# A change to a kernel

A Trainium2 kernel in raw Bass for eight cores. Each change is traced through the code before it is run; then its result is given, and at the end why.

## The inputs

From the reference program:

~~~python
kernel_name = 'mk_sandwich_d1_jaxref_1024_27425e'
def setup_inputs(seed: int = 0):
    np.random.seed(seed)
    _w = jnp.asarray
    def _L0_attn_setup():
        import jax, jax.numpy as jnp
        import numpy as np
        NUM_HEADS = 16
        WINDOW = 256
        def _sliding_window_attn(x, wq, wk, wv, wo):
            B, S, D = x.shape
            H, W = (NUM_HEADS, WINDOW)
            Dh = D // H
            nb = S // W
            def proj(w):
                y = (x @ w.T).reshape(B, nb, W, H, Dh)
                return y.transpose(0, 3, 1, 2, 4)
            q = proj(wq)
            k = proj(wk)
            v = proj(wv)
            zpad = jnp.zeros((B, H, 1, W, Dh), dtype=x.dtype)
            kpad = jnp.concatenate([zpad, k], axis=2)
            vpad = jnp.concatenate([zpad, v], axis=2)
            k2 = jnp.concatenate([kpad[:, :, :-1], kpad[:, :, 1:]], axis=3)
            v2 = jnp.concatenate([vpad[:, :, :-1], vpad[:, :, 1:]], axis=3)
            scores = jnp.einsum('bhjqd,bhjkd->bhjqk', q, k2) / jnp.sqrt(jnp.asarray(Dh, dtype=x.dtype))
            qi = jnp.arange(W)[:, None]
            ki = jnp.arange(2 * W)[None, :]
            band = (ki >= qi + 1) & (ki <= qi + W)
            kpos_ok = (jnp.arange(nb)[:, None, None] - 1) * W + ki[None] >= 0
            mask = band[None] & kpos_ok
            neg = jnp.finfo(scores.dtype).min
            scores = jnp.where(mask[None, None], scores, neg)
            attn = jax.nn.softmax(scores, axis=-1)
            out = jnp.einsum('bhjqk,bhjkd->bhjqd', attn, v2)
            out = out.transpose(0, 2, 3, 1, 4).reshape(B, S, D)
            return out @ wo.T
        key = jax.random.key(seed)
        k1, k2, k3, k4, k5 = jax.random.split(key, 5)
        B, S, D = (2, 4096, 1024)
        scale = 0.02
        return {'x': jax.random.normal(k1, (B, S, D), dtype=jnp.float32), 'wq': jax.random.normal(k2, (D, D), dtype=jnp.float32) * scale, 'wk': jax.random.normal(k3, (D, D), dtype=jnp.float32) * scale, 'wv': jax.random.normal(k4, (D, D), dtype=jnp.float32) * scale, 'wo': jax.random.normal(k5, (D, D), dtype=jnp.float32) * scale}
    _L0_attn_in = _L0_attn_setup()
    def _L0_ffn_setup():
        import jax, jax.numpy as jnp
        import numpy as np
        INPUT_SIZE = 1024
        OUTPUT_SIZE = 1024
        key = jax.random.key(seed)
        kx, kt, kp, ktn, kpn = jax.random.split(key, 5)
        x = jax.random.normal(kx, (8, 2048, INPUT_SIZE), dtype=jnp.float32)
        theta = jax.random.normal(kt, (INPUT_SIZE, OUTPUT_SIZE), dtype=jnp.float32) * 0.02
        phi = jax.random.normal(kp, (INPUT_SIZE, OUTPUT_SIZE), dtype=jnp.float32) * 0.02
        theta_noise = jax.random.normal(ktn, (INPUT_SIZE, OUTPUT_SIZE), dtype=jnp.float32) * 0.01
        phi_noise = jax.random.normal(kpn, (INPUT_SIZE, OUTPUT_SIZE), dtype=jnp.float32) * 0.01
        return {'x': x, 'theta': theta, 'phi': phi, 'theta_noise': theta_noise, 'phi_noise': phi_noise}
    _L0_ffn_in = _L0_ffn_setup()
    _d = {
        "L0_attn_x": _L0_attn_in["x"],
        "L0_attn_wq": _L0_attn_in["wq"],
        "L0_attn_wk": _L0_attn_in["wk"],
        "L0_attn_wv": _L0_attn_in["wv"],
        "L0_attn_wo": _L0_attn_in["wo"],
        "L0_ffn_theta": _L0_ffn_in["theta"],
        "L0_ffn_phi": _L0_ffn_in["phi"],
        "L0_ffn_theta_noise": _L0_ffn_in["theta_noise"],
        "L0_ffn_phi_noise": _L0_ffn_in["phi_noise"],
    }
    _x0 = _d["L0_attn_x"]
    _d["L0_attn_x"] = jax.random.normal(jax.random.fold_in(jax.random.key(seed), 1), (16, 2048, 1024), dtype=_x0.dtype)
    del _x0
    return _d
~~~

## The kernel

This version passes the check below. Parts that the changes do not touch are left out, as marked.

~~~python
import contextlib
import numpy as np
import ml_dtypes
import concourse.bass as bass
import concourse.mybir as mybir
from concourse.bass_utils import run_bass_kernel_spmd
F32 = mybir.dt.float32
BF16 = mybir.dt.bfloat16
AF = mybir.ActivationFunctionType
ALU = mybir.AluOpType
AX = mybir.AxisListType
D = 1024
DH = 64
W = 256
KC = 8
# ... lines 16 to 23 left out
class Prog:
# ... lines 25 to 28 left out
    def wait(self, *toks):
        for tok in toks:
            if tok is None:
                continue
            ctr, val = tok
            if self.seen.get(ctr, 0) < val:
                self.seen[ctr] = val
                self.ops.append((None, ctr.sem, val))
    def do(self, fn):
        self.ops.append((fn, None, 0))
    def inc(self, fn):
        self.ctr.v += 1
        self.ops.append((fn, self.ctr.sem, 1))
        return (self.ctr, self.ctr.v)
# ... lines 43 to 46 left out
    def turn(self, ctr, out, in_):
# ... lines 48 to 50 left out
    def emit(self, eng):
        for fn, sem, n in self.ops:
            if fn is None:
                eng.wait_ge(sem, n)
            elif sem is None:
# ... lines 56 to 58 left out
def build_nc(seqs=2, nblk=8):
    NB = seqs * nblk
# ... lines 61 to 64 left out
    w_d = [nc.dram_tensor(n, [D, D], F32, kind="ExternalInput").ap()
           for n in ["wkT", "wqT", "wvT", "woT"]]
    tr_d = [[nc.dram_tensor(n, [D, D], F32, kind="ExternalInput").ap() for n in p]
# ... lines 68 to 72 left out
    trig_d = nc.dram_tensor("trig", [2, 2, 128, KC * D], BF16).ap()
    sums_d = nc.dram_tensor("sums", [2, 2, 128, 8192], BF16).ap()
    with contextlib.ExitStack() as ctx:
        E = ctx.enter_context
        wreg = [E(nc.sbuf_tensor(f"wreg{i}", [128, 16384], BF16)) for i in range(4)]
        x_sb = E(nc.sbuf_tensor("x_sb", [128, 2048], F32))
        xth = E(nc.sbuf_tensor("xth", [128, 2048], BF16))
        xtl = E(nc.sbuf_tensor("xtl", [128, 2048], BF16))
        q_sb = E(nc.sbuf_tensor("q_sb", [128, 2048], F32))
        k_sb = E(nc.sbuf_tensor("k_sb", [128, 4096], F32))
        v_sb = E(nc.sbuf_tensor("v_sb", [128, 4096], F32))
        p_sb = E(nc.sbuf_tensor("p_sb", [128, 1536], F32))
        pt_sb = E(nc.sbuf_tensor("pt_sb", [128, 1536], F32))
        aoh = E(nc.sbuf_tensor("aoh", [128, 2048], BF16))
        aol = E(nc.sbuf_tensor("aol", [128, 2048], BF16))
        o_sb = E(nc.sbuf_tensor("o_sb", [128, 1024], F32))
        r_sb = E(nc.sbuf_tensor("r_sb", [128, 2048], F32))
        xnh = E(nc.sbuf_tensor("xnh", [128, 2048], BF16))
        mask = E(nc.sbuf_tensor("mask_s", [128, 256], F32))
        eye = E(nc.sbuf_tensor("eye_s", [128, 128], F32))
# ... lines 93 to 99 stand in the diff
        c_const = new("d_const")
        c_x = [new(f"d_x{i}") for i in range(2)]
        c_xt = [new(f"d_xt{i}") for i in range(2)]
        c_w = [new(f"d_w{i}") for i in range(6)]
# ... lines 104 to 108 left out
        c_cs = [new(f"d_cs{i}") for i in range(2)]
        c_res = [new(f"d_res{i}") for i in range(2)]
        c_y = [new(f"d_y{i}") for i in range(2)]
        c_ws = [new(f"d_ws{i}") for i in range(2)]
# ... lines 113 to 127 stand in the diff
                r0 = blk * W + tt * 128
                tok["x", tt] = sp.dma(c_x[tt], x_sb[:, tt * 1024:(tt + 1) * 1024], src[r0:r0 + 128, :])
        load_x(x_d, 0)
        sp.dma(c_const, cst[:], cst_d)
        sp.dma(c_const, eye[:], eye_d)
        t_const = sp.dma(c_const, mask[:], mask_d)
        ac.wait(t_const)
        ac.inc(lambda e: e.activation(stats[:, 220:221], eye[:, 0:1], AF.Copy))
        def ln_stats(src, base, i, waits):
            dv.wait(*waits)
            for h in range(2):
                o = base + i * 12 + h * 6
                t = dv.inc(lambda e, o=o, h=h: e.bn_stats(
                    stats[:, o:o + 6], src[:, h * 512:(h + 1) * 512]))
            return t
        def ln_rstd(base, n, t):
# ... lines 144 to 152 left out
            po.wait(t, t_const)
# ... lines 154 to 161 left out
        def ln_x(split=True):
# ... lines 163 to 170 left out
            def high(i):
                hi = xnh[:, i * 1024:(i + 1) * 1024]
                ac.wait(*tok["xn", i], tok.get("xt_done"))
                tok["xn", i] = (ac.inc(lambda e: e.activation(hi, halves[i], AF.Copy)),)
            def low(i):
                hi = xnh[:, i * 1024:(i + 1) * 1024]
                lo = x_sb[:].bitcast(BF16)[:, i * 2048:i * 2048 + 1024]
                th = tok["xn", i][0]
                dv.wait(th)
                tl = dv.inc(lambda e: e.scalar_tensor_tensor(
                    lo, halves[i], 1.0, hi, op0=ALU.mult, op1=ALU.subtract))
                tok["xn", i] = (th, tl)
            parts = [lambda: stat(0), lambda: stat(1), rstd, lambda: app(0), lambda: app(1)]
# ... lines 184 to 188 left out
        def xt_fill(f, waits):
            dsth, dstl = xts[0]
            b = TB[f % 2]
            pe.wait(*tok["xn", 0], *tok["xn", 1], t_const, *bfree[b])
            t = None
            for i in range(4):
                kc, tt = 2 * f + i // 2, i % 2
                t = pe.inc(lambda e, i=i, kc=kc, tt=tt, b=b: e.transpose(
                    bank[b][:, i * 128:(i + 1) * 128],
                    x_sb[:, tt * 1024 + kc * 128:tt * 1024 + (kc + 1) * 128], eye[:]))
            dh = dsth[:, f * 512:(f + 1) * 512]
            dl = dstl[:, f * 512:(f + 1) * 512]
            ac.wait(t, *waits)
            th = ac.inc(lambda e, b=b: e.activation(dh, bank[b][:], AF.Copy))
            dv.wait(th, *waits)
            tl = dv.inc(lambda e, b=b: e.scalar_tensor_tensor(
                dl, bank[b][:], 1.0, dh, op0=ALU.mult, op1=ALU.subtract))
            bfree[b] = (tl,)
            tok["xt", 0, f] = (th, tl)
            tok["xt_pe"] = t
# ... lines 209 to 216 left out
        def xt_first():
            dsth, dstl = xts[0]
            done = [None] * 4
# ... lines 220 to 226 left out
            for f in range(4):
                dh, dl = dsth[:, f * 512:(f + 1) * 512], dstl[:, f * 512:(f + 1) * 512]
                ac.wait(done[f])
                th = ac.inc(lambda e, f=f, dh=dh: e.activation(dh, bank[4 + f][:], AF.Copy))
                dv.wait(th)
                tl = dv.inc(lambda e, f=f, dh=dh, dl=dl: e.scalar_tensor_tensor(
                    dl, bank[4 + f][:], 1.0, dh, op0=ALU.mult, op1=ALU.subtract))
                bfree[4 + f] = (tl,)
                tok["xt", 0, f] = (th, tl)
            tok["xt_pe"] = done[3]
        def xt_rows(par, waits):
            xlo = x_sb[:].bitcast(BF16)
            sp.wait(*waits, *tok["xn", 0], *tok["xn", 1])
            for tt in range(2):
                for dst, src in zip(xts[par], (xnh[:, tt * 1024:(tt + 1) * 1024],
                                               xlo[:, tt * 2048:tt * 2048 + 1024])):
                    out = dst.rearrange("p (k t) -> p k t", t=256)[:, :, tt * 128:(tt + 1) * 128]
                    t = sp.turn(c_xt[par], out, src)
            for f in range(4):
                tok["xt", par, f] = (t,)
            tok["xt_done"] = t
# ... lines 248 to 277 stand in the diff
                sc = 1.0
# ... lines 279 to 347 stand in the diff
                t = ln_stats(o_sb[:], LN_O, 0, [te])
                st["t"] = ln_rstd(LN_O, 1, t)
            def app():
                tn = ln_apply(o_sb[:], o_sb[:], LN_O, 0, st["t"])
                r = r_sb[:, tt * 1024:(tt + 1) * 1024]
                po.wait(tn, tok["r"])
                ta = po.inc(lambda e: e.tensor_tensor(r, r, o_sb[:], ALU.add))
                tok["o_free"] = ta
                r0 = g * W + tt * 128
                sp.wait(ta)
                tok["x2"] = sp.dma(c_x2, x2_d[r0:r0 + 128, :], r)
            return [stat, app]
        def tiles(g, qs):
            return (range(2 - qs, 3) if g % nblk == 0 else range(3))
        def unit(e, qs):
            return (2 * e + qs) * 384
        def scores(g, hp, qs):
# ... lines 365 to 372 stand in the diff
            if not j0 and g % 2 == 1:
                pieces.append((0, 384, 0, qs * 128))
            else:
                if not j0:
                    pieces.append((0, k0, (g - 1) % 2, qs * 128))
                pieces.append((max(k0, c0), 384, g % 2, max(k0, c0) - k0))
            t = None
            for n, (a, b, buf, tk) in enumerate(pieces):
                for e2 in range(2):
                    lq = q_sb[64 * e2:64 * e2 + 64, hp * 256 + qs * 128:hp * 256 + qs * 128 + 128]
                    o = hp * 512 + buf * 256 + tk
                    rk = k_sb[64 * e2:64 * e2 + 64, o:o + b - a]
                    t = pe.inc(lambda e, sb=sbk[e2], a=a, b=b, lq=lq, rk=rk: e.matmul(
                        bank[sb][:, a:b], lq, rk, start=True, stop=True))
# ... lines 387 to 391 left out
            for e2 in range(2):
                pu = p_sb[:, unit(e2, qs) + c0:unit(e2, qs) + c1]
                sc = bank[sbk[e2]][:, c0:c1]
# ... lines 395 to 403 left out
                ac.wait(tm, tok.get(("t", qs)))
# ... lines 405 to 410 left out
            po.wait(texp, tr)
# ... lines 412 to 415 left out
        def transposes(g, hp, qs):
            ps = tiles(g, qs)
            c0 = ps[0] * 128
            for e2 in range(2):
                u = unit(e2, qs)
                b = TB[e2]
                pe.wait(tok["p", e2, qs], *bfree[b])
                t = None
                for p in ps:
                    t = pe.inc(lambda e, p=p, u=u, b=b: e.transpose(
                        bank[b][:, p * 128:(p + 1) * 128], p_sb[:, u + p * 128:u + (p + 1) * 128], eye[:]))
                tok["t", qs] = t
                dst, src = pt_sb[:, u + c0:u + 384], bank[b][:, c0:384]
                if e2 == 0:
                    ac.wait(t, tok.get("av_last"))
                    te = ac.inc(lambda e, dst=dst, src=src: e.activation(dst, src, AF.Copy))
                else:
                    dv.wait(t, tok.get("av_last"))
                    te = dv.inc(lambda e, dst=dst, src=src: e.tensor_copy(dst, src))
                bfree[b] = (te,)
# ... lines 436 to 442 stand in the diff
            t = None
            both = (0, 256)
            plan = [(cv, 256, 768, both), (cv + 1024, 640, 768, (128, 256))]
            if not j0:
                plan = [(pv + 1024, 128, 640, both), plan[0], (pv, 0, 128, (0, 128)), plan[1]]
            for n, (vo, a, z, (q0, q1)) in enumerate(plan):
                for e2 in range(2):
                    lv = v_sb[:, vo + (2 * hp + e2) * DH:vo + (2 * hp + e2 + 1) * DH]
                    base = e2 * 768
                    if q1 - q0 == 256:
                        rp = pt_sb[:, base + a:base + z].rearrange("p (a b) -> p a b", b=256)[:, :, 0:128]
                        out = bank[b][64 * e2:64 * e2 + 64, h0:h0 + 256].rearrange("p (a b) -> p a b", b=128)
                    else:
                        rp = pt_sb[:, base + a:base + z]
                        out = bank[b][64 * e2:64 * e2 + 64, h0 + q0:h0 + q1]
                    t = pe.inc(lambda e, lv=lv, rp=rp, out=out, s=(n == 0), z2=(n == len(plan) - 1):
# ... lines 459 to 479 stand in the diff
            tok["wl", which, c] = sp.dma(ctr, stage.rearrange("p (a d) -> p a d", d=D), src)
        def tile_load(which, kc, stage, ctr):
            src = w_d[which][kc * 128:(kc + 1) * 128, :]
            tok["wl", which, kc // 2] = tok["wlt", kc] = sp.dma(ctr, stage, src)
        def tile_hi(which, kc, stage, waits=()):
            dh = wreg[which][:, kc * 1024:(kc + 1) * 1024]
            ac.wait(*waits)
            th = ac.inc(lambda e: e.activation(dh, stage, AF.Copy))
            tok["wh", which, kc // 2] = tok["wth", which, kc] = th
        def tile_lo(which, kc, stage):
            dh = wreg[which][:, kc * 1024:(kc + 1) * 1024]
            dl = wreg[which][:, 8192 + kc * 1024:8192 + (kc + 1) * 1024]
            th = tok["wth", which, kc]
            dv.wait(th)
            tl = dv.inc(lambda e: e.scalar_tensor_tensor(
                dl, stage, 1.0, dh, op0=ALU.mult, op1=ALU.subtract))
            tok["wt2", which, kc] = tok["wc", which, kc // 2] = tok["w", which] = (th, tl)
        def weight_hi(which, c, stage, waits=()):
            dh = wreg[which][:, c * 2048:(c + 1) * 2048]
            ac.wait(tok["wl", which, c], *waits)
            tok["wh", which, c] = ac.inc(lambda e: e.activation(dh, stage, AF.Copy))
        def weight_lo(which, c, stage, waits=()):
            dh = wreg[which][:, c * 2048:(c + 1) * 2048]
            dl = wreg[which][:, 8192 + c * 2048:8192 + (c + 1) * 2048]
            th = tok["wh", which, c]
            dv.wait(tok["wl", which, c], th, *waits)
            tl = dv.inc(lambda e: e.scalar_tensor_tensor(
                dl, stage, 1.0, dh, op0=ALU.mult, op1=ALU.subtract))
            tok["wc", which, c] = tok["w", which] = (th, tl)
        def weight_pair(which, c, stage, waits=()):
            weight_hi(which, c, stage, waits)
            weight_lo(which, c, stage, waits)
        def first_kq(which):
            t = [None] * 8
            for kc in range(KC):
                th, tl = tok.get(("wt2", which, kc), tok["wc", which, kc // 2])
                xh = xth[:, kc * 256:(kc + 1) * 256]
                xl = xtl[:, kc * 256:(kc + 1) * 256]
                for lows in range(2):
                    pe.wait(*((tl,) if lows else (th, *tok["xt", 0, kc // 2])))
                    for m in range(8):
                        if kc == 0 and lows == 0:
                            pe.wait(*bfree[m])
                        terms = three(wh(which, kc, m * 128, 128), wl(which, kc, m * 128, 128), xh, xl)
                        for i in ((2,) if lows else (0, 1)):
                            a, r = terms[i]
                            f = lambda e, m=m, a=a, r=r, s=(kc == 0 and i == 0), z=(kc == 7 and i == 2): \
                                e.matmul(bank[m][:, 0:256], a, r, start=s, stop=z)
                            if kc == 7 and i == 2:
                                t[m] = pe.inc(f)
# ... lines 530 to 536 stand in the diff
            a, b = r_sb[:, 0:1024], r_sb[:, 1024:2048]
            return [lambda: trig_load(which, kc, c0, a, b), lambda: None, lambda: None,
                    lambda: trig_sum(which, a, b), lambda: trig_sin(which, a, b),
                    lambda: (trig_high(b), quarter_sums(a, b, 0)),
# ... lines 541 to 543 left out
        def trig_load(which, kc, c0, a, b):
            sp.wait(tok.get("x2"), tok.get("trig_free"), tok.get("wo_stage"))
            for n, dst in enumerate((a, b)):
                for i in range(2):
                    r0 = (kc + 4 * i) * 128
                    src = tr_d[which][n][r0:r0 + 128, :].rearrange("p (j c) -> p j c", j=2)[:, :, c0:c0 + 256]
# ... lines 550 to 558 left out
        def trig_sin(which, a, b):
            ac.wait(tok["trig_sum"], t_const)
# ... lines 561 to 565 left out
        def quarter_sums(a, b, n):
            q = lambda v, i, w=1: v[:, i * 256:(i + w) * 256]
            dv.wait(tok["trig_sin"], tok.get("quarters"))
# ... lines 569 to 578 left out
        def trig_high(v):
            ac.wait(tok["trig_sin"], tok.get("quarters"), tok.get("o_free"), tok.get("trig_st"))
            tok["trig_hi"] = ac.inc(lambda e: e.activation(obf[:, 0:1024], v, AF.Copy))
        def trig_low(v):
            th = tok["trig_hi"]
            dv.wait(th)
            tok["trig_lo"] = dv.inc(lambda e: e.scalar_tensor_tensor(
                obf[:, 1024:2048], v, 1.0, obf[:, 0:1024], op0=ALU.mult, op1=ALU.subtract))
        def trig_store(which, kc, c0):
            sp.wait(tok["trig_hi"], tok["trig_lo"])
            for n in range(2):
                for i in range(2):
                    o = (kc + 4 * i) * D
                    dst = trig_d[which, n, :, o:o + D].rearrange("p (j c) -> p j c", j=2)[:, :, c0:c0 + 256]
                    src = obf[:, n * 1024 + i * 512:n * 1024 + (i + 1) * 512].rearrange("p (j c) -> p j c", j=2)
                    tok["trig_st"] = sp.dma(c_ts, dst, src)
            tok["o_free"] = tok["trig_st"]
        def sums_store(which, kc, c0):
            tok["trig_free"] = tok["trig_lo"]
            sp.wait(tok["trig_hi"], tok["trig_lo"])
            for n in range(2):
                dst = sums_d[which, n].rearrange("p (q k) -> p q k", q=4)[:, :, kc * 512 + c0:kc * 512 + c0 + 256]
                src = obf[:, n * 1024:(n + 1) * 1024].rearrange("p (q c) -> p q c", q=4)
                tok["trig_st"] = sp.dma(c_ts, dst, src)
            tok["o_free"] = tok["trig_st"]
        def load_res(g):
            sp.wait(tok.get("x2"), tok.get("trig_free"), tok.get("wo_stage"))
# ... lines 606 to 610 left out
        sq, mg = f32v[:, 4096:6144], f32v[:, 6144:8192]
        def load_trig(waits):
            sp.wait(*waits)
            for r in range(2):
                for n in range(2):
                    tok["wt", r] = sp.dma(c_cs[r], wreg[r][:, n * 8192:(n + 1) * 8192], trig_d[r, n])
        def load_resid2(b):
            sp.wait(tok.get(("y", b % 2)))
            for tt in range(2):
                r0 = b * W + tt * 128
# ... lines 621 to 662 stand in the diff
                dv.wait(te)
                t = dv.inc(lambda e: e.tensor_add(m, m, sqh))
                ac.wait(t)
                st["t"] = ac.inc(lambda e: e.activation(m, m, AF.Sqrt))
            def stat():
                dv.wait(st["t"])
                o = LN_M[tt] + nh * 6
                st["t"] = dv.inc(lambda e: e.bn_stats(stats[:, o:o + 6], m))
                if fin:
                    st["t"] = ln_rstd(LN_M[tt], 1, st["t"])
            def app():
                row = tt * 1024
                dst = res[b % 2][:, row:row + 1024]
                both = mg[:, row:row + 1024]
                r0 = b * W + tt * 128
                for h in (1, 0):
                    mh, rh = both[:, h * 512:(h + 1) * 512], dst[:, h * 512:(h + 1) * 512]
                    tn = ln_apply(mh, mh, LN_M[tt], 0, st["t"])
                    q = (dv, po)[h]
                    q.wait(tn, tok["res", b % 2])
                    ta = q.inc(lambda e, rh=rh, mh=mh: e.tensor_tensor(rh, rh, mh, ALU.add))
                    tok["mg", tt, h] = ta
                for h in (0, 1):
                    sp.wait(tok["mg", tt, h])
                    tok["y", b % 2] = sp.dma(c_y[b % 2], y_d[r0:r0 + 128, h * 512:(h + 1) * 512],
                                             dst[:, h * 512:(h + 1) * 512])
            return [root, stat, app] if fin else [root, stat]
# ... lines 690 to 702 left out
        def load_sums(r, waits):
            sp.wait(*waits)
            for n in range(2):
                tok["ws", r] = sp.dma(c_ws[r], sums[r][n], sums_d[r, n])
        def rows_parts(b):
# ... lines 708 to 719 left out
            def diff(out, i0, i1, op, *waits):
                dv.wait(*waits)
# ... lines 722 to 728 left out
            def high(key, dst, src, *waits):
                ac.wait(*waits)
                st["h", key] = ac.inc(lambda e: e.activation(dst, src, AF.Copy))
            def low(key, dst, src, hi, *waits):
                dv.wait(st["h", key], *waits)
# ... lines 734 to 776 left out
        def wino(b):
            par = b % 2
            bk, st = {}, {}
            def product(r, name, xp, wp):
                first = (r, name) not in bk
                if first:
                    bk[r, name] = dense_bank()
                    pe.wait(*bfree[bk[r, name]])
# ... lines 785 to 787 left out
                pe.wait(tok["wx", par, kind, p], tok["wt", r])
# ... lines 789 to 806 left out
            def keep(r, name, n, t):
                ac.wait(t, tok.get(("hold", n)))
# ... lines 809 to 815 left out
            def square(r, tt, nh, src, t):
                dst = part(r, tt, nh)
                ac.wait(t, tok.get(("mg", tt, nh)))
                te = ac.inc(lambda e: e.activation(dst, src, AF.Square))
# ... lines 820 to 822 left out
            def total(r, name, n, tt, nh, t):
                dst, src = part(r, tt, nh), bank[bk[r, name]]
                dv.wait(t, st["keep", n], tok.get(("mg", tt, nh)))
                te = dv.inc(lambda e: e.tensor_tensor(dst, src[:], hold[n], ALU.add))
# ... lines 827 to 862 left out
        def run(steps, n):
            for _ in range(min(n, len(steps))):
                steps.pop(0)()
# ... lines 866 to 869 left out
        for kc, ctr in ((0, c_w[0]), (1, c_w[5])):
# ... lines 871 to 877 left out
        for kc in range(2):
# ... lines 879 to 888 left out
        if NB > 1:
            for f in ln_x(False):
                f()
        st_o = [(r_sb[:], c_w[4]), (v_sb[:, 2048:4096], c_w[5])]
        for c in range(2):
            weight_load(3, c, *st_o[c])
        for c in range(4):
# ... lines 896 to 913 stand in the diff
            return ([lambda: wo_tile(k0, False)]
                    + [lambda k=k: (wo_tile(k, True), wo_tile(k + 1, False)) for k in range(k0, k0 + 3)]
                    + [lambda: wo_tile(k0 + 3, True)])
        later += [lambda: None] * 5 + wo_parts(0)
        later += [lambda c=c: weight_load(3, c, *st_o[c % 2], tok["wc", 3, c - 2]) for c in (2, 3)]
        later += [lambda: None] * 4 + wo_parts(4)
        pend, done = [], 5
# ... lines 921 to 982 stand in the diff
                    elif g + 2 == NB:
                        load_x(x2_d, 0, [*gone, tok["x2"]])
                    elif NB > 1:
                        load_x(x2_d, 1, [*gone, tok["x2"]])
                if s == 2 and g > 0:
                    chunks = range((g - 1) * 16 // (NB - 2), min(g * 16 // (NB - 2), 16))
                    for i in chunks:
                        later += trig_chunk(i)
                    done = 5 if len(chunks) < 2 else 6
                if s == done:
                    while later:
                        later.pop(0)()
                    load_res(g)
                if s == (2 if last else done) and NB > 1:
                    later += ln_x()
                if s == 7 and g == NB - 2:
                    load_trig([tok["trig_st"], tok["kq", 0, g + 1, 7], tok["kq", 1, g + 1, 7]])
                if s == 1 and last:
                    sp.wait(tok["v", g, 1])
                    load_resid2(0)
                if s == 6 and last:
                    while later:
                        later.pop(0)()
# ... lines 1006 to 1014 stand in the diff
        load_sums(0, [tok["o_pe", NB - 1]])
# ... lines 1016 to 1032 stand in the diff
            for n, f in enumerate(wino(b)):
                f()
                if later:
                    later.pop(0)()
                if n > 0:
                    run(rows, 1)
        while later:
            later.pop(0)()
        sp.wait(tok["y", 0], tok.get(("y", 1)))
# ... lines 1042 to 1103 left out
~~~

## The check

Each version is built for the chip and then run in the instruction-level simulator with its race detector on. The run must end, and the outputs must be finite and agree with the reference within bounds. A version can fail by a data race, a semaphore race, a deadlock, NaN or inf, wrong values, a read of memory that it has not written, or a refusal by the build. The simulator fills memory that was never written with NaN and refuses most reads of bytes that still belong to an earlier tile.

## Change 1, to the kernel above

~~~diff
--- before.py
+++ after.py
@@ -93,7 +93,7 @@
         cst = E(nc.sbuf_tensor("cst_s", [128, 8], F32))
         stats = E(nc.sbuf_tensor("stats", [128, 224], F32))
         bank = [E(nc.psum_tensor(f"pb{i}", [128, 512], F32)) for i in range(8)]
-        DB, SB, TB, AB = (0, 1), (2, 3, 4), (5, 6), 7
+        SB, TB, AB = (2, 3, 4, 5), (6, 7), 7
         def new(name):
             return Ctr(E(nc.semaphore(name)))
         pe, dv, ac, po, sp = (Prog(new(n)) for n in ["s_pe", "s_dv", "s_ac", "s_po", "s_sp"])
@@ -113,15 +113,37 @@
         c_xw = [new(f"d_xw{i}") for i in range(4)]
         tok = {}
         bfree = {b: () for b in range(8)}
-        turn = {"d": 0, "s": 0, "banks": DB, "staged": True}
+        turn = {"d": 0, "h": 0, "staged": True}
         def wh(r, kc, c0, n):
             return wreg[r][:, kc * 1024 + c0:kc * 1024 + c0 + n]
         def wl(r, kc, c0, n):
             return wreg[r][:, 8192 + kc * 1024 + c0:8192 + kc * 1024 + c0 + n]
         def dense_bank():
-            b = turn["banks"][turn["d"] % len(turn["banks"])]
+            b = turn["d"] % 8
             turn["d"] += 1
             return b
+        def small_bank():
+            turn["h"] ^= 1
+            return turn["h"], bank[turn["h"]][:, 0:256]
+        def unit_steps(waits, pairs, done):
+            st = {}
+            def step(half):
+                if half == 0:
+                    st["b"] = small_bank()
+                    pe.wait(*waits(), *bfree[st["b"][0]])
+                key, out = st["b"]
+                t = None
+                for i in range(12 * half, 12 * half + 12):
+                    toks, a, r = pairs[i]
+                    pe.wait(*toks())
+                    f = lambda e, a=a, r=r, i=i: e.matmul(out, a, r, start=(i == 0), stop=(i == 23))
+                    if i == 23:
+                        t = pe.inc(f)
+                    else:
+                        pe.do(f)
+                if half == 1:
+                    bfree[key] = (done(out, t),)
+            return [lambda: step(0), lambda: step(1)]
         def load_x(src, blk, waits=()):
             sp.wait(*waits)
             for tt in range(2):
@@ -248,30 +270,14 @@
         def three(hi_a, lo_a, hi_b, lo_b):
             return [(hi_a, hi_b), (hi_a, lo_b), (lo_a, hi_b)]
         def kq_steps(g, m, which):
-            st = {}
-            def step(half):
-                if half == 0:
-                    st["b"] = dense_bank()
-                    pe.wait(*tok["w", which], *bfree[st["b"]])
-                b = st["b"]
-                t = None
-                for kc in range(4 * half, 4 * half + 4):
-                    pe.wait(*tok["xt", 0, kc // 2])
-                    xh = xth[:, kc * 256:(kc + 1) * 256]
-                    xl = xtl[:, kc * 256:(kc + 1) * 256]
-                    for i, (a, r) in enumerate(three(wh(which, kc, m * 128, 128),
-                                                     wl(which, kc, m * 128, 128), xh, xl)):
-                        f = lambda e, a=a, r=r, s=(kc == 0 and i == 0), z=(kc == 7 and i == 2): \
-                            e.matmul(bank[b][:, 0:256], a, r, start=s, stop=z)
-                        if kc == 7 and i == 2:
-                            t = pe.inc(f)
-                        else:
-                            pe.do(f)
-                if half == 1:
-                    kq_out(g, m, which, b, t)
-            return [lambda: step(0), lambda: step(1)]
-        def kq_out(g, m, which, b, t):
-            ac.wait(t, tok.get(("s", g - 1, m)))
+            pairs = []
+            for kc in range(KC):
+                xh, xl = (v[:, kc * 256:(kc + 1) * 256] for v in (xth, xtl))
+                pairs += [(lambda kc=kc: tok["xt", 0, kc // 2], a, r) for a, r in three(
+                    wh(which, kc, m * 128, 128), wl(which, kc, m * 128, 128), xh, xl)]
+            return unit_steps(lambda: tok["w", which], pairs, lambda out, t: kq_out(g, m, which, out, t))
+        def kq_out(g, m, which, src, t):
+            ac.wait(t, tok.get(("s", g - 1, m)), tok.get(("aside", g - 1)) if which == 0 and m < 2 else None)
             if which == 0:
                 o = m * 512 + (g % 2) * 256
                 dst = k_sb[:, o:o + 256]
@@ -279,69 +285,45 @@
             else:
                 dst = q_sb[:, m * 256:(m + 1) * 256]
                 sc = 0.125
-            te = ac.inc(lambda e: e.activation(dst, bank[b][:, 0:256], AF.Copy, scale=sc))
-            bfree[b] = (te,)
+            te = ac.inc(lambda e: e.activation(dst, src, AF.Copy, scale=sc))
             tok["kq", which, g, m] = te
+            return te
+        def tok_pairs(hi, lo, which, tt, n4, toks):
+            pairs = []
+            for kc in range(KC):
+                c = kc * 256 + tt * 128
+                pairs += [(lambda kc=kc: toks(kc), a, r) for a, r in three(
+                    hi[:, c:c + 128], lo[:, c:c + 128], wh(which, kc, n4 * 256, 256),
+                    wl(which, kc, n4 * 256, 256))]
+            return pairs
         def v_steps(g, nh):
-            st = {}
-            def step(k2):
-                if k2 == 0:
-                    st["b"] = (dense_bank(), dense_bank())
-                    pe.wait(*tok["w", 2], *bfree[st["b"][0]], *bfree[st["b"][1]])
-                pe.wait(*tok["xt", 0, k2])
-                last = [None, None]
-                for kc in (2 * k2, 2 * k2 + 1):
-                    for tt in range(2):
-                        b = st["b"][tt]
-                        xh = xth[:, kc * 256 + tt * 128:kc * 256 + (tt + 1) * 128]
-                        xl = xtl[:, kc * 256 + tt * 128:kc * 256 + (tt + 1) * 128]
-                        for i, (a, r) in enumerate(three(xh, xl, wh(2, kc, nh * 512, 512),
-                                                         wl(2, kc, nh * 512, 512))):
-                            f = lambda e, a=a, r=r, b=b, s=(kc == 0 and i == 0), \
-                                z=(kc == 7 and i == 2): e.matmul(bank[b][:], a, r, start=s, stop=z)
-                            if i == 2:
-                                last[tt] = pe.inc(f)
-                            else:
-                                pe.do(f)
-                tok["v_pe", k2] = last[1]
-                if k2 == 3:
-                    for tt in range(2):
-                        b = st["b"][tt]
-                        dst = v_sb[:, (g % 2) * 2048 + tt * 1024 + nh * 512:
-                                   (g % 2) * 2048 + tt * 1024 + (nh + 1) * 512]
-                        dv.wait(last[tt], tok.get(("av", g - 1, 4 * nh + 3)), tok.get("wo_hi"))
-                        te = dv.inc(lambda e, b=b, dst=dst: e.tensor_copy(dst, bank[b][:]))
-                        bfree[b] = (te,)
-                        tok["v", g, nh] = te
-            return [lambda k2=k2: step(k2) for k2 in range(4)]
-        def o_steps(g, tt, nh):
-            st = {}
-            def step(third):
-                if third == 0:
-                    st["b"] = dense_bank()
-                    pe.wait(*tok["w", 3], *tok["ao", g], *bfree[st["b"]])
-                b = st["b"]
-                pairs = []
-                for kc in range(KC):
-                    ah = aoh[:, kc * 256 + tt * 128:kc * 256 + (tt + 1) * 128]
-                    al = aol[:, kc * 256 + tt * 128:kc * 256 + (tt + 1) * 128]
-                    pairs += three(ah, al, wh(3, kc, nh * 512, 512), wl(3, kc, nh * 512, 512))
-                t = None
-                for i in range(8 * third, 8 * third + 8):
-                    a, r = pairs[i]
-                    f = lambda e, a=a, r=r, i=i: e.matmul(bank[b][:], a, r, start=(i == 0), stop=(i == 23))
-                    if i == 23:
-                        t = pe.inc(f)
-                    else:
-                        pe.do(f)
-                if third == 2:
-                    tok["o_pe", g] = t
-                    ac.wait(t, tok.get("o_free"))
-                    te = ac.inc(lambda e: e.activation(o_sb[:, nh * 512:(nh + 1) * 512], bank[b][:], AF.Copy))
-                    bfree[b] = (te,)
-                    if nh == 1:
-                        later.extend(ln_o(g, tt, te))
-            return [lambda k=k: step(k) for k in range(3)]
+            def done(tt, n4, out, t):
+                o = (g % 2) * 2048 + tt * 1024 + n4 * 256
+                ac.wait(t, tok.get(("av", g - 1, 4 * nh + 3)), *tok.get("wo_st", ()))
+                te = ac.inc(lambda e: e.activation(v_sb[:, o:o + 256], out, AF.Copy))
+                tok["v", g, nh], tok["v_pe"] = te, t
+                return te
+            steps = []
+            for tt in range(2):
+                for n4 in (2 * nh, 2 * nh + 1):
+                    steps += unit_steps(lambda: tok["w", 2],
+                                        tok_pairs(xth, xtl, 2, tt, n4, lambda kc: tok["xt", 0, kc // 2]),
+                                        lambda out, t, tt=tt, n4=n4: done(tt, n4, out, t))
+            return steps
+        def o_steps(g, tt):
+            def done(n4, out, t):
+                tok["o_pe", g] = t
+                ac.wait(t, tok.get("o_free"))
+                te = ac.inc(lambda e: e.activation(o_sb[:, n4 * 256:(n4 + 1) * 256], out, AF.Copy))
+                if n4 == 3:
+                    later.extend(ln_o(g, tt, te))
+                return te
+            steps = []
+            for n4 in range(4):
+                steps += unit_steps(lambda: (*tok["w", 3], *tok["ao", g], tok["aside", g]),
+                                    tok_pairs(aoh, aol, 3, tt, n4, lambda kc: ()),
+                                    lambda out, t, n4=n4: done(n4, out, t))
+            return steps
         def ln_o(g, tt, te):
             st = {"t": te}
             def stat():
@@ -365,8 +347,7 @@
             j0 = g % nblk == 0
             ps = tiles(g, qs)
             c0, c1 = ps[0] * 128, 384
-            sbk = [SB[(turn["s"] + e2) % 3] for e2 in range(2)]
-            turn["s"] += 2
+            sbk = SB[2 * qs:2 * qs + 2]
             pe.wait(tok["kq", 0, g, hp], tok["kq", 1, g, hp], *bfree[sbk[0]], *bfree[sbk[1]])
             pieces = []
             k0 = 256 - qs * 128
@@ -436,7 +417,7 @@
                 tok["pt", e2, qs] = te
         def attend(g, hp):
             j0 = g % nblk == 0
-            b, h0 = AB, (hp % 2) * 256
+            b, h0 = AB, 0
             pe.wait(*(tok["pt", e2, qs] for e2 in range(2) for qs in range(2)))
             pe.wait(tok["v", g, hp // 4], *bfree[b])
             pv, cv = ((g - 1) % 2) * 2048, (g % 2) * 2048
@@ -459,21 +440,29 @@
                                e.matmul(out, lv, rp, start=s, stop=z2))
             tok["av", g, hp] = t
             tok["av_last"] = t
-            if hp == 0:
-                return None
-            if hp == 1:
-                return lambda: attend_out(g, aoh[:, 0:512], aol[:, 0:512], bank[b][:])
-            cols = slice(hp * 256, (hp + 1) * 256)
-            return lambda: attend_out(g, aoh[:, cols], aol[:, cols], bank[b][:, h0:h0 + 256])
-        def attend_out(g, dh, dl, av):
+            if hp < 2:
+                o = ((g + 1) % 2) * 256
+                cols = slice(hp * 256, (hp + 1) * 256)
+                th, tl = (k_sb[:, m * 512 + o:m * 512 + o + 256].bitcast(BF16)[:, cols] for m in range(2))
+                attend_out(g, th, tl, bank[b][:, 0:256], tok["s", g, 1])
+            else:
+                cols = slice(hp * 256, (hp + 1) * 256)
+                attend_out(g, aoh[:, cols], aol[:, cols], bank[b][:, 0:256], tok.get(("o_pe", g - 1)))
+        def attend_out(g, dh, dl, av, gone):
             t = tok["av_last"]
-            ac.wait(t, tok.get(("o_pe", g - 1)))
+            ac.wait(t, gone)
             th = ac.inc(lambda e: e.activation(dh, av, AF.Copy))
-            dv.wait(t, th, tok.get(("o_pe", g - 1)))
+            dv.wait(t, th)
             tl = dv.inc(lambda e: e.scalar_tensor_tensor(
                 dl, av, 1.0, dh, op0=ALU.mult, op1=ALU.subtract))
             bfree[AB] = (th, tl)
             tok["ao", g] = (th, tl)
+        def from_aside(g):
+            o = ((g + 1) % 2) * 256
+            po.wait(*tok["ao", g], tok.get(("o_pe", g - 1)))
+            for m, dst in enumerate((aoh, aol)):
+                src = k_sb[:, m * 512 + o:m * 512 + o + 256].bitcast(BF16)
+                tok["aside", g] = po.inc(lambda e, dst=dst, src=src: e.tensor_copy(dst[:, 0:512], src))
         def weight_load(which, c, stage, ctr, waits=()):
             src = w_d[which][c * 256:(c + 1) * 256, :].rearrange("(a p) d -> p a d", p=128)
             sp.wait(*waits)
@@ -530,7 +519,7 @@
                             else:
                                 pe.do(f)
             for m in range(8):
-                kq_out(0, m, which, m, t[m])
+                bfree[m] = (kq_out(0, m, which, bank[m][:, 0:256], t[m]),)
         obf = o_sb[:].bitcast(BF16)
         def trig_chunk(i):
             which, kc, c0 = i // 8, i % 8 // 2, i % 2 * 256
@@ -621,42 +610,23 @@
                 tok["res", b % 2] = sp.dma(c_res[b % 2], res[b % 2][:, tt * 1024:(tt + 1) * 1024],
                                            x2_d[r0:r0 + 128, :])
         def f_steps(b, tt, nh, r):
-            st = {}
             fh, fl = xts[b % 2]
-            def step(third):
-                if third == 0:
-                    st["b"] = dense_bank()
-                    pe.wait(tok["wt", r], *bfree[st["b"]])
-                bk = st["b"]
-                pairs = []
-                for kc in range(KC):
-                    ah = fh[:, kc * 256 + tt * 128:kc * 256 + (tt + 1) * 128]
-                    al = fl[:, kc * 256 + tt * 128:kc * 256 + (tt + 1) * 128]
-                    pairs += three(ah, al, wh(r, kc, nh * 512, 512), wl(r, kc, nh * 512, 512))
-                t = None
-                for i in range(8 * third, 8 * third + 8):
-                    a, rr = pairs[i]
-                    pe.wait(*tok["xt", b % 2, i // 6])
-                    f = lambda e, a=a, rr=rr, i=i: e.matmul(bank[bk][:], a, rr, start=(i == 0), stop=(i == 23))
-                    if i == 23:
-                        t = pe.inc(f)
-                    else:
-                        pe.do(f)
-                if third == 2:
+            def done(n4, out, t):
+                o = tt * 1024 + n4 * 256
+                dst = (sq if r == 0 else mg)[:, o:o + 256]
+                tok["f_pe", b % 2] = t
+                ac.wait(t, tok.get(("mg", tt, nh)))
+                te = ac.inc(lambda e: e.activation(dst, out, AF.Square))
+                if r == 1 and n4 % 2 == 1:
                     o = tt * 1024 + nh * 512
-                    dst = (sq if r == 0 else mg)[:, o:o + 512]
-                    tok["f_pe", b % 2] = t
-                    ac.wait(t, tok.get(("mg", tt, nh)))
-                    te = ac.inc(lambda e: e.activation(dst, bank[bk][:], AF.Square))
-                    bfree[bk] = (te,)
-                    if r == 1:
-                        parts = ln_m(b, tt, nh, nh == 1, dst, sq[:, o:o + 512], te)
-                        if turn["staged"]:
-                            later.extend(parts)
-                        else:
-                            for f in parts:
-                                f()
-            return [lambda k=k: step(k) for k in range(3)]
+                    later.extend(ln_m(b, tt, nh, nh == 1, mg[:, o:o + 512], sq[:, o:o + 512], te))
+                return te
+            steps = []
+            for n4 in (2 * nh, 2 * nh + 1):
+                steps += unit_steps(lambda: (tok["wt", r],),
+                                    tok_pairs(fh, fl, r, tt, n4, lambda kc: tok["xt", b % 2, kc // 2]),
+                                    lambda out, t, n4=n4: done(n4, out, t))
+            return steps
         def ln_m(b, tt, nh, fin, m, sqh, te):
             st = {}
             def root():
@@ -896,18 +866,19 @@
             weight_pair(2, c, st_a[c][0], tok["w", 1])
         first_kq(1)
         steps = v_steps(0, 0)
+        run(steps, 4)
+        scores(0, 0, 0)
         run(steps, 2)
-        scores(0, 0, 0)
-        run(steps, 1)
         scores(0, 0, 1)
-        run(steps, 1)
+        run(steps, 2)
         later = []
         def wo_tile(kc, low):
             c, h = kc // 2, kc % 2
             stage = st_o[c % 2][0][:, h * 1024:(h + 1) * 1024]
             if low:
                 tile_lo(3, kc, stage)
-                tok["wo_hi"], tok["wo_stage"] = tok["w", 3]
+                tok["wo_st"] = tok["w", 3]
+                tok["wo_stage"] = tok["w", 3][1]
             else:
                 tile_hi(3, kc, stage, [tok["wl", 3, c], *(x for i in range(4) for x in tok["wc", 2, i])])
         def wo_parts(k0):
@@ -921,62 +892,53 @@
         for g in range(NB):
             last = g == NB - 1
             for s in range(HP):
-                dense = []
                 if s == 0:
                     dense = v_steps(g, 1)
-                    if g > 0:
-                        dense += o_steps(g - 1, 0, 0) + o_steps(g - 1, 0, 1)
+                    outs = o_steps(g - 1, 0) + o_steps(g - 1, 1) if g > 0 else []
+                    dense, outs = (dense + outs[:4], outs[4:]) if g > 0 else (dense[:6], dense[6:])
                     if not last:
                         nextkq = [f for m in range(8) for w in range(2) for f in kq_steps(g + 1, m, w)]
                     else:
                         pend = ffn(0)
-                elif s == 1 and g > 0:
-                    dense = o_steps(g - 1, 1, 0) + o_steps(g - 1, 1, 1)
+                elif s == 1:
+                    dense = outs
                 elif s < 7 and not last:
-                    n = (5 if s < 5 else 6) if g == 0 else (7 if s in (2, 6) else 6)
+                    n = 7 if s in (2, 6) else 6
                     dense, nextkq = nextkq[:n], nextkq[n:]
                 elif last:
                     n = -(-len(pend) // (8 - s))
                     dense, pend = pend[:n], pend[n:]
                 else:
                     dense = v_steps(g + 1, 0)
-                def fill(f):
-                    if s == 0 and g == 0 and NB > 1:
-                        xt_fill(f, [tok.get(("v_pe", f))])
-                def nxt(qs):
-                    if s < 7:
-                        scores(g, s + 1, qs)
-                    elif not last:
-                        scores(g + 1, 0, qs)
                 def go(n):
-                    if later:
-                        later.pop(0)()
+                    for k in (n - n // 2, n // 2):
+                        if later and (k or not n):
+                            later.pop(0)()
+                        run(dense, k)
+                        n = 1
+                n = len(dense)
+                transposes(g, s, 0)
+                go(n // 4)
+                if s == 1 and g == 0 and NB > 1:
                     run(dense, n)
-                per = {4: [1, 1, 1, 1, 0], 5: [1, 1, 1, 1, 1], 6: [1, 1, 1, 1, 2],
-                       7: [1, 2, 1, 1, 2]}.get(len(dense), [2, 2, 2, 2, 2])
-                if len(dense) == 4 and s in (2, 3, 4, 5, 6):
-                    per = [1, 1, 1, 0, 1]
-                transposes(g, s, 0)
-                go(per[0])
-                fill(0)
-                nxt(0)
-                go(per[1])
+                    xt_fill(0, [tok["v_pe"]])
+                    xt_fill(1, [tok["v_pe"]])
                 transposes(g, s, 1)
-                go(per[2])
-                fill(1)
-                nxt(1)
-                go(per[3])
-                fill(2)
-                fill(3)
+                go((n + 1) // 4)
+                if s == 1 and g == 0 and NB > 1:
+                    xt_fill(2, [tok["v_pe"]])
+                    xt_fill(3, [tok["v_pe"]])
+                if s < 7 or not last:
+                    for qs in range(2):
+                        scores(*((g, s + 1) if s < 7 else (g + 1, 0)), qs)
+                go((n + 2) // 4)
                 if s == 0 and g > 0:
-                    xt_rows(0, [tok["v", g, 1], tok["v_pe", 3]])
-                evict = attend(g, s)
-                if s > 1:
-                    evict()
-                go(per[4])
+                    xt_rows(0, [tok["v", g, 1], tok["v_pe"]])
+                attend(g, s)
+                go((n + 3) // 4)
                 if s == 1:
-                    evict()
-                if s == 0:
+                    from_aside(g)
+                if s == (0 if g > 0 else 1):
                     gone = [tok["xt_done"] if g > 0 else tok["xt_pe"]]
                     if g + 2 < NB:
                         load_x(x_d, g + 2, gone)
@@ -1006,9 +968,8 @@
                     next_rows(0)
         load_sums(1, [tok["av_last"]])
         steps = ffn(1)
-        run(steps, 3)
-        for n, f in enumerate(o_steps(NB - 1, 0, 0) + o_steps(NB - 1, 0, 1)
-                              + o_steps(NB - 1, 1, 0) + o_steps(NB - 1, 1, 1)):
+        run(steps, 4)
+        for f in o_steps(NB - 1, 0) + o_steps(NB - 1, 1):
             f()
             if later:
                 later.pop(0)()
@@ -1016,17 +977,15 @@
         while later:
             run(steps, 1)
             later.pop(0)()
-        turn["banks"] = DB + SB[:2]
         tok["wino", 0] = tok["wino", 1] = tok["o_pe", NB - 1]
         tok["s_rows"], tok["a_rows"] = (tok["x2"], tok["o_free"]), tok["xt_done"]
         rows = rows_parts(2)
-        run(steps, len(steps) - 17)
+        run(steps, len(steps) - 22)
         while steps:
             run(steps, 1)
             run(rows, 1)
             if later:
                 later.pop(0)()
-        turn["banks"] = tuple(range(8))
         for b in range(2, NB):
             load_resid2(b)
             rows = rows_parts(b + 1) if b + 1 < NB else []
~~~

### Trace

1. Hunks in order.
- Bank map: `SB=(2,3,4,5)`, `TB=(6,7)`, `AB=7`; dense units alternate banks 0 and 1.
- `small_bank` and `unit_steps`: a 24-matmul, 256-column unit cut into two halves.
- `kq_steps`/`kq_out`: same work through units, with an extra wait on `aside`.
- `v_steps`: four units, 8 steps, evicted by ScalarE instead of VectorE.
- `o_steps(g, tt)`: four units, 8 steps, into `o_sb`.
- `scores`: fixed banks per `qs`. `attend`: always columns 0:256 of bank 7; head pairs 0 and 1 go to a spare part of `k_sb`.
- `from_aside`: GpSimd copies into `aoh`/`aol`.
- `f_steps`, `first_kq`, `wo_st`: adapted.
- Main loop: new quotas, new `go`, moved `xt_fill`, `load_x`, `attend`. Tail: new counts.

2. Bank 7 is shared by `TB[1]` and `AB`. `transposes` waits `*bfree[b]` and leaves `bfree[b] = (te,)`; `attend` waits `*bfree[b]`, and `attend_out` leaves `(th, tl)`. Each PE writer therefore waits for the last reader. The reads by ScalarE and VectorE are chained by `dv.wait(t, th)`. No conflict appears here.

3. Banks 0 and 1: unit n takes bank 1, unit n+1 bank 0. `pe.wait(*waits(), *bfree[st["b"][0]])` in half 0 needs the eviction of unit n-2, and that unit's half 1 is already emitted since units run whole in list order. Closed. After `first_kq`, `bfree[m] = (kq_out(...),)` covers the initial users.

4. Does the aside area collide with K? For block g it is `m * 512 + ((g + 1) % 2) * 256`, i.e. heads pair m of block g-1. Its last readers are `scores(g, 0..1)`. `attend(g, 0)` comes after `scores(g, 1, qs)` in the same trip, and ScalarE waits `tok["s", g, 1]`; the line that sets it is left out. VectorE follows through `th`. Widths: 256 fp32 are 512 bf16, and `cols` is 0:256 or 256:512, inside. K of block g+1 lands there from s=2 onward, behind `tok.get(("aside", g - 1))` as seen from g+1. GpSimd touches only SBUF, which is legal.

5. `from_aside(g)` writes `aoh[:, 0:512]` with `po.wait(*tok["ao", g], tok.get(("o_pe", g - 1)))`. At s=1 it stands after the last `go`, so all sixteen output steps of g-1 are emitted and `o_pe` is final. For g=0 there are none. This closes.

6. Quotas. `nextkq` has 8*2*2 = 32 steps; s=2..6 take 7+6+6+6+7 = 32. `go(n//4)`, `(n+1)//4`, `(n+2)//4`, `(n+3)//4` add to n. At s=0, g>0, n=12: 9 steps are run before `xt_rows`, and v needs 8, so `tok["v_pe"]` is the last one. At g=0, s=1 the two remaining v steps run before `xt_fill(0)`, whose writers wait `tok["v_pe"]`. Both are sound.

7. `v_sb` upper half is the wo stage. `done` waits `*tok.get("wo_st", ())`, the pair (th, tl) of the last tile emitted; v of block 1 comes at s=7, after the drain at s=5. Closed.

8. `o_sb` is one buffer for both `tt`. Its eviction waits `ac.wait(t, tok.get("o_free"))`, a token read when the step is emitted. `tok["o_free"] = ta` is set in `app` of `ln_o`, which sits in `later`. Is `app` for tt=0 always emitted before the first eviction of tt=1?

9. Run g=1. `outs` = 8 + 8 steps; s=0 takes `outs[:4]` (tt=0, n4=0 and 1). At s=1 `dense` has 12 steps: indices 0-3 are tt=0, n4=2 and 3; 4-11 are tt=1. Every `go` gets 3, so k runs over (2, 1): pop, run 2, pop, run 1.
- First `go(3)`: indices 0, 1, then 2.
- Second `go(3)`: pop (older work, if any); run indices 3 and 4. Index 3 is half 1 of n4=3, so `later.extend(ln_o(g, tt, te))` appends `[stat, app]`. Index 4 is half 0 of tt=1, n4=0. Next pop: at best `stat`. Run index 5: half 1 of tt=1, n4=0, so `done(0, out, t)` is emitted.
- Third `go(3)`: the pop gives `app`, at the earliest.

10. So index 5 emits `activation(o_sb[:, 0:256], out, AF.Copy)` with an `o_free` older than tt=0's `app` (absent or from earlier work). `app` then emits `ln_apply(o_sb[:], o_sb[:], LN_O, 0, st["t"])`, which reads and rewrites all 1024 columns, and the GpSimd add reading `o_sb[:]`. `ln_apply` waits `st["t"]`, the statistics of tt=0, emitted before index 5.

11. Could another chain order them? The eviction waits PE's `t`, and PE waits for weights, `ao`, `aside` and `bfree` of bank 0 or 1, none of which includes tt=0's normalisation. In the other direction, the printed start of the apply is `po.wait(t, t_const)`; the rest of its body is left out, but it is passed no token of index 5. The x2 row's `po.wait(tn, tok["r"])` names none itself; what `tn` carries was not followed. The engines are independent, and nothing makes ScalarE's write of columns 0:256 wait for the normalisation's accesses. Even when `later` held older entries, first-in-first-out would only delay `app` more. This repeats for g=1..15.

12. The tail pops after every step: index 7 finishes tt=0, pop `stat`, index 8, pop `app`, index 9 evicts. With an empty queue that order holds; the fault is in the main loop alone.

13. Deadlock: the waits visited all name tokens emitted earlier, so no cycle was found. Block 0 runs no output steps, so nothing found above comes before g=1, s=1. The overwrite would also give wrong rows of x2, but the unordered pair on `o_sb[:, 0:256]` is met first and does not depend on the schedule. Forecast: a data race on `o_sb` between the eviction of tt=1, n4=0 and the layer-norm apply of tt=0.

Verdict before the run: it fails with a data race (chance of passing: 5 in 100).

### Result

The version failed with a data race.

~~~text
RaceCondition: Single-core race (core 0)
WRITE(o_sb) without proper synchronization with prior op READ(o_sb) which is DVE instruction #189, but this WRITE is only synchronized with DVE instructions through #187.
Prior Instruction I-21864 : DVE BNStats out=[dt.float32@stats_set+64:[[224, 128], [1, 6]]] in=[dt.float32@o_sb_set:[[1024, 128], [1, 512]]]  update:S[s_dv]++1
Current Instruction I-27050 : ACT Activation out=[dt.float32@o_sb_set:[[1024, 128], [1, 256]]] in=[dt.float32@pb1_set:[[512, 128], [1, 256]], 0, 1, 0] func=ActivationFunctionType.Copy  update:S[s_ac]++1
~~~

## Trying a fix

Steps 8 to 10 found it: the ACT write of `o_sb[:, 0:256]` (I-27050) knows DVE only through #187, while tt=0's BNStats is #189. A repair must emit tt=0's `stat` and `app` before that eviction reads `o_free`; done inside `done`, this covers main loop and tail.

~~~diff
--- before.py
+++ after.py
@@ -314,4 +314,6 @@
             def done(n4, out, t):
                 tok["o_pe", g] = t
+                while tt == 1 and n4 == 0 and later:
+                    later.pop(0)()
                 ac.wait(t, tok.get("o_free"))
                 te = ac.inc(lambda e: e.activation(o_sb[:, n4 * 256:(n4 + 1) * 256], out, AF.Copy))
~~~

The eviction of tt=1, n4=0 now waits for tt=0's GpSimd add, which follows the statistics and the apply, so `o_sb` and the `LN_O` statistics are both ordered. The drained entries wait only for work already emitted, so no cycle should arise. Remaining risk is a second fault hidden behind the first, in the moved transposes, the aside copies, or the tail's feed-forward tokens, which rest partly on left-out lines. Chance of passing: 72 in 100.

The patched version passed the check.

The pass agrees with the order that the code shows: tt=0's `app` is emitted before the eviction reads `o_free`; on a chip the patched version was not run. It cures the fault and keeps the change, though the `while` empties all of `later`, not just tt=0's entries. `f_steps` reads `tok.get(("mg", tt, nh))` in the same way and still relies on pop order. The forecast's "wait only for work already emitted" rests partly on left-out lines.

## Why change 1 failed

The rule is the code's own: a write must wait for the last reader's token or for one ordered after it, and a token read with `tok.get` counts as it stands when the step is emitted. The original kernel had six tt=1 steps at s=1, with `per` [1,1,1,1,2]; three pops came before index 2's eviction, and `app` needs two. A chip would be harmed: the engines synchronise only through semaphores, so rows can be overwritten before being normalised.

The trace in hindsight. Steps 9 and 10 decided it; the trip count of 3, 3, 3, 3 and index 5 recount correctly. Step 13 is off on the pair: "the layer-norm apply of tt=0"; the message names the BNStats of `stat`, a read step 10 passed over, though the missing `o_free` wait is the same cause. Step 11 guessed: "the printed start of the apply is `po.wait(t, t_const)`" stands between left-out lines, so its function is not shown. Step 4 rested on a left-out `tok["s", g, 1]`. The patched version's pass supports steps 2 to 7 on the aside area, bank order, quotas and `wo_st`, all of which it keeps. Step 12's tail order in the failing version was not run; the patched version drains the queue there too.

To carry over. When a change alters how many steps run between deferred callbacks, count the pops and check that the callback that sets a buffer's free token is emitted before the next writer reads that token.
